# A change to a kernel

A Trainium2 kernel in raw Bass. Each change is traced through the code before it is run; then its result is given, and at the end why.

## The inputs

From the reference program:

~~~python
kernel_name = 'mk_conv_attn_hybrid_d2_conv_nchw256_r4_36733f'
~~~

The reference program's inputs, by name, type and shape:

~~~text
x: float32 [32, 64, 16, 16]
L0_conv_w1: float32 [576, 64]
L0_conv_b1: float32 [576]
L0_conv_w2: float32 [576, 64]
L0_conv_b2: float32 [576]
L0_conv_bias: float32 [64]
L1_attn_rotations: float32 [1, 64, 4, 4]
L1_attn_norm1_g: float32 [64]
L1_attn_norm1_b: float32 [64]
L1_attn_q_w: float32 [64, 64]
L1_attn_kv_w: float32 [64, 128]
L1_attn_norm2_g: float32 [64]
L1_attn_norm2_b: float32 [64]
L1_attn_fc1_w: float32 [64, 256]
L1_attn_fc1_b: float32 [256]
L1_attn_fc2_w: float32 [256, 64]
L1_attn_fc2_b: float32 [64]
L1_ffn_router_w: float32 [8, 64]
L1_ffn_w1: float32 [8, 682, 64]
L1_ffn_w2: float32 [8, 64, 682]
L1_ffn_w3: float32 [8, 682, 64]
~~~

## The kernel

This version passes the check below. Parts that the changes do not touch are left out, as marked.

~~~python
from contextlib import ExitStack
import concourse.bass as bass
from concourse import mybir
from concourse.bass import ds
P = 128
B, C, HH, WW = 32, 64, 16, 16
N = HH * WW
T = B * N
GB = 4
NG = B // GB
GT = GB * N
NJ = GT // P
HASHES, BUCKETS = 4, 8
M = HASHES * BUCKETS
HEADS = 8
DH = C // HEADS
DFF = 4 * C
NE = 8
HID = 682
CH = (HID + P - 1) // P
MT = 256
REG = T + MT
NT = (2 * T + NE * (MT - 1)) // MT
ROW = 2 * C + 2
# ... lines 25 to 30 stand in the diff
NU = CH // 2
W_SLOTS = 4
X_SLOTS = 8
MIX = 5
FIRST_ROUND = 1
ROUND_TILES = [0, 9, 8, 8, 8, 8, 8]
BURST_TILES = [(4, 5), (5, 5), (5, 5), (4, 5), (2, 9)]
MIXED = sum(ROUND_TILES)
ROUND_TILES.append(NT - MIXED)
ROUNDS = len(ROUND_TILES)
ROUND_OF = [r for r in range(ROUNDS) for _ in range(ROUND_TILES[r])]
# ... lines 42 to 45 left out
F32 = mybir.dt.float32
U32 = mybir.dt.uint32
AX = mybir.AxisListType
VW = C + HEADS
CONSTS = dict(ident=P, pair_mean=P, before=P, ones=P, descend=BUCKETS, head_of=HEADS, v_mask=2 * VW, batch_mean=M,
              region=NE * NJ, scan_keep=NE * (NJ + 1), k_rows=T // MT, k_full=T // MT, tile_no=1, tile_at=1,
              pad=2 * ROW)
SMALLS = dict(bias2=1, g1=1, b1=1, g2=1, b2=1, fc1_bias0=2, q_rot=C + M, kv=2 * C, fc1=DFF, fc2=2 * C, fc2_bias=C,
              router=2 * NE)
def places_of(table):
    at, n = {}, 0
    for name, wide in table.items():
        at[name] = (n, n + wide)
        n += wide
    return at, n
CONST_AT, NCONST = places_of(CONSTS)
SMALL_AT, NSMALL = places_of(SMALLS)
def hybrid_block(nc, x, consts, smalls, weights, out):
    with ExitStack() as ctx:
        def sb(name, shape, dt=F32):
            return ctx.enter_context(nc.sbuf_tensor(name, shape, dt))
        def ps(name, shape, dt=F32):
            return ctx.enter_context(nc.psum_tensor(name, shape, dt))
        def sem(name):
            return ctx.enter_context(nc.semaphore(name))
        rows = nc.dram_tensor("expert_rows", (NE * REG + MT, ROW), F32).ap()
# ... lines 72 to 77 left out
        ident = const_of("ident")
        pair_mean = const_of("pair_mean")
        before = const_of("before")
# ... lines 81 to 91 left out
        pad = const_of("pad").rearrange("p (h w) -> p h w", h=2)
        bias2 = small_of("bias2")
        g1 = small_of("g1")
        b1 = small_of("b1", C)
        g2 = small_of("g2")
        b2 = small_of("b2", C)
        fc1_bias0 = small_of("fc1_bias0")
        q_rot = small_of("q_rot")
        kv = small_of("kv", C)
        fc1_n = small_of("fc1")
# ... lines 102 to 105 left out
        fc1_bias = sb("fc1_bias", [P, 2])
        diag_g1 = sb("diag_g1", [C, C + 1])
        q_rot_s = sb("q_rot_s", [P, C + M])
        q_rot_bias = sb("q_rot_bias", [P, 2])
        k_aug = sb("k_aug", [C + 1, C])
        v_aug = sb("v_aug", [C + 1, VW])
        fc1_s = sb("fc1_s", [P, DFF])
# ... lines 113 to 185 left out
        pos = sb("pos", [P, NG, 2, NJ], U32)
        wtok = sb("wtok", [P, NJ, C])
        srow = sb("srow", [P, ROW_SLOTS, 2, NJ, ROW])
        cnt8 = sb("cnt8", [P, NE])
        over = sb("over", [P, NE, T // MT])
# ... lines 191 to 197 left out
        pad_row = sb("pad_row", [P, NE], U32)
        full = sb("full", [P, NE])
# ... lines 200 to 204 left out
        tile_expert = sb("tile_expert", [P, ROUNDS], U32)
        tile_row = sb("tile_row", [P, ROUNDS], U32)
        xin = sb("xin", [P, X_SLOTS, 2, ROW])
        wbuf = sb("wbuf", [P, W_SLOTS, WROW])
# ... lines 209 to 217 stand in the diff
        bk5 = ps("bk5", [P, 512])
        bk67 = ps("bk67", [P, 2, 512])
        bk6, bk7 = bk67[:, 0, :], bk67[:, 1, :]
        t_ps = bk0[:, :]
# ... lines 222 to 228 left out
        h1_ps = [bk12[:, 0, :], bk12[:, 1, :], bk34[:, 0, :]]
# ... lines 230 to 235 left out
        def xt_of(t):
            return h1_ps[1 if t - 1 in FIRST_IN else 0][:, 0:MT]
        def y_bank(t):
            return (bk7, bk0)[(BURST_END[t] - 1 - t) % 2]
        waited = sem("waited")
        consts_loaded = sem("consts_loaded")
        smalls_loaded = sem("smalls_loaded")
        setup_ready = sem("setup_ready")
        proj_ready = sem("proj_ready")
        pe_setup = sem("pe_setup")
        dve_setup = sem("dve_setup")
# ... lines 247 to 320 left out
        scattered = [sem(f"scattered{b}") for b in range(ROW_SLOTS)]
# ... lines 322 to 326 left out
        xin_loaded = [sem(f"xin_loaded{b}") for b in range(X_SLOTS)]
        w_loaded = [sem(f"w_loaded{b}") for b in range(W_SLOTS)]
        y_scattered = [sem(f"y_scattered{b}") for b in range(X_SLOTS)]
        xt_turned = sem("xt_turned")
        xs_ready = sem("xs_ready")
        h1_ready = sem("h1_ready")
        h3_ready = sem("h3_ready")
        silu_ready = sem("silu_ready")
        unit_ready = sem("unit_ready")
# ... lines 336 to 344 stand in the diff
            queue.dma_start(rows[ds(row, MT), :].rearrange("(h p) w -> p h w", h=2), pad).then_inc(pads_written, 16)
        @block.sync
        def _(sp):
            def load_x(a):
                sp.dma_start(xg[:, a % 2, :, :, :].rearrange("p s h w -> p s (h w)"), x_groups[a])\
                    .then_inc(x_loaded[a % 2], 16)
            load_x(0)
            sp.dma_start(const[:, :], consts).then_inc(consts_loaded, 16)
            sp.dma_start(small[:, :], smalls).then_inc(smalls_loaded, 16)
            load_x(1)
            def load_next_x(i):
                if i + 2 < NG:
                    sp.wait_ge(xn_ready, 2 * (i + 1))
                    sp.wait_ge(xres_ready, 2 * (i + 1))
                    load_x(i + 2)
            def write_pads(k):
                sp.wait_ge(pads_ready, 1)
                if k == PAD_STEPS:
                    write_pad(sp, NE * REG)
                for e in range(2 * k, min(2 * k + 2, NE)):
                    write_pad(sp, sp.value_load(pad_row[0:1, e:e + 1], min_val=0, max_val=NE * REG - MT))
            def load_weights(t):
                r = ROUND_OF[t]
                s = t - ROUND_AT[r]
                sp.wait_ge(sched_ready, r - FIRST_ROUND + 1)
                wait(sp, down_done, t - W_SLOTS + 1)
                expert = sp.value_load(tile_expert[s:s + 1, r:r + 1], min_val=0, max_val=NE - 1)
                sp.dma_start(wbuf[:, t % W_SLOTS, :], weights[ds(expert, 1)].rearrange("e p n -> (e p) n"))\
                    .then_inc(w_loaded[t % W_SLOTS], 16)
            def load_rows(t):
                r = ROUND_OF[t]
                s = t - ROUND_AT[r]
                if s == 0:
                    for b in range(ROW_SLOTS):
                        sp.wait_ge(scattered[b], 2 * NJ * 16 * ((r - b) // ROW_SLOTS + 1))
                if t == MIXED:
                    sp.wait_ge(pads_written, 16 * (NE + 1))
                wait(sp, y_scattered[t % X_SLOTS], 32 * (t // X_SLOTS))
                row = sp.value_load(tile_row[s:s + 1, r:r + 1], min_val=0, max_val=NE * REG)
                sp.dma_start(xin[:, t % X_SLOTS, :, :], rows[ds(row, MT), :].rearrange("(h p) w -> p h w", h=2))\
# ... lines 385 to 392 stand in the diff
                    load_rows(t)
            def burst(i, part):
                for t in range(*BURSTS[i, part]):
                    if PADS_AT <= t <= PADS_AT + PAD_STEPS:
                        write_pads(t - PADS_AT)
                    load_tile(t + W_SLOTS - 1)
            for i in range(MIX):
# ... lines 400 to 402 left out
            for t in range(W_SLOTS - 1):
                load_tile(t)
            for i in range(MIX, NG + 2):
                store_t2(i - 2)
# ... lines 407 to 414 stand in the diff
            g.memset(v_aug[0:C, C:VW], 0.0)
            g.memset(pooled[:, 1, C:C + 1], 1.0)
            g.memset(c_mhalf[:, :], -0.5)
            g.memset(xpad[:, :, :, :], 0.0)
            g.memset(hsum[:, :, :, :], 0.0)
            g.memset(n1[:, NJ, :], 1.0)
# ... lines 421 to 426 stand in the diff
            g.tensor_tensor(diag_g1[:, 0:C], ident[0:C, 0:C], g1[0:C, :].broadcast_to([C, C]), ALU.mult)
            rot = q_rot[:, C:C + M].rearrange("c (h n) -> c h n", h=HASHES)
            g.tensor_scalar(rot[:, :, BUCKETS // 2:], rot[:, :, 0:BUCKETS // 2], -1.0, None, ALU.mult)\
                .then_inc(setup_ready, 1)
            def group_rstd(a):
# ... lines 432 to 437 left out
                g.tensor_tensor(gshift[:, :], gneg[:, :], grstd[:, :], ALU.mult).then_inc(pool_step, 1)
# ... lines 439 to 464 left out
            def residual(c):
                pool.wait_ge(att_read, 2 * c + 2)
                pool.wait_ge(ut_ready, c + 1)
                wait(pool, t2_ready, c)
                g.tensor_tensor(x2t[:, :, :].rearrange("p j c -> p (j c)"),
                                u_tok[:, c % 2, :, :].rearrange("p j c -> p (j c)"),
# ... lines 471 to 477 stand in the diff
                    pool.wait_ge(dest_ready, d + 1)
                    pool.wait_ge(row_copied, d + 1)
                    pool.wait_ge(pos_ready, d + 1)
                    pool.sem_inc(waited, 1)
                k, j = m % 2, m // 2
                g.indirect_dma_start(
                    rows[0:NE * REG, :], bass.IndirectOffsetOnAxis(ap=pos[:, d, k, j:j + 1], axis=0),
                    srow[:, d % ROW_SLOTS, k, j, :], None).then_inc(scattered[d % ROW_SLOTS], 16)
            def scatter(d, first, n):
                for m in range(first, first + n):
# ... lines 488 to 496 stand in the diff
                        out[:, :],
                        bass.IndirectOffsetOnAxis(ap=xin[:, t % X_SLOTS, h, ROW - 1:ROW].bitcast(U32), axis=0),
                        yout[:, t % X_SLOTS, h, :], None, compute_op=ALU.add)\
                        .then_inc(y_scattered[t % X_SLOTS], 16)
            def burst(i, part, between):
                first, end = BURSTS[i, part]
                for t in range(first, end):
                    if t > first + 1:
                        scatter_results(t - 2)
                    between(t - first)
                scatter_results(end - 2)
                scatter_results(end - 1)
            def iteration(i, a=None, b=None, c=None, d=None, e=None):
                last = i == MIX - 1
# ... lines 511 to 522 left out
            def mixed_iteration(i, a=None, b=None, c=None, d=None):
                if i == MIX:
                    run(c, residual)
                    scatter(MIX - 4, 5, 3)
                    run(d, rstd3)
                    scatter(MIX - 4, 8, 8)
# ... lines 529 to 531 left out
                else:
                    run(a, group_rstd)
                    if i == MIX + 1:
                        scatter(MIX - 2, 8, 4)
                def in_first(k):
                    if k == 0:
                        run(c, rstd3)
                        if i == MIX + 1:
                            scatter(MIX - 2, 12, 4)
                    if k == 3 and i > MIX:
                        run(b, unit_sum)
                def in_second(k):
# ... lines 544 to 548 left out
                    if i == MIX:
# ... lines 550 to 555 left out
                    elif i < NG + 1 and k < 4:
# ... lines 557 to 560 left out
                if i == MIX:
                    run(d, row_destinations)
                    run(d, scatter, 0, 8)
                else:
                    run(c, row_destinations)
                    run(c, scatter, 0, 6 if i < NG + 1 else 16)
# ... lines 567 to 589 stand in the diff
                mm(gvar_ps, pair_mean, chvar[:, :], start=True, stop=True).then_inc(gvar_done, 1)
            def convolution(a, s):
# ... lines 592 to 598 stand in the diff
                    mm(o, xres[:, s, h0:h0 + 8, :], ident, start=True, stop=False, is_transpose=True)
                    for dy in range(3):
                        last = mm(o, hsum[:, s, h0 + dy:h0 + dy + 8, :], ident, start=False, stop=dy == 2, is_transpose=True)
                if s == 1:
                    last.then_inc(t_ready, 1)
            def turn_n1(a):
# ... lines 605 to 611 stand in the diff
            def rotate(b):
                pe.wait_ge(n1t_ready, b + 1)
                wait(pe, ssub_ready, 4 * b)
                for q in range(NJ // 2):
                    for par in range(2):
                        last = mm(bk12[q * M:(q + 1) * M, par, 0:P], half_of(par, q_rot_s)[:, C:C + M],
                                  half_of(par, n1t)[:, q * P:(q + 1) * P], start=True, stop=True)
                last.then_inc(rot_ready, 1)
            def queries(b):
                wait(pe, probt_ready, 4 * b)
                for f in range(2):
                    for par in range(2):
                        of_f = half_of(par, n1t).rearrange("c (b f t) -> c b f t", b=2, f=2)[:, :, f, :]
                        last = mm(bk34[f * C:(f + 1) * C, par, 0:2 * P].rearrange("c (b t) -> c b t", b=2),
                                  half_of(par, q_rot_s)[:, 0:C], of_f, start=True, stop=True)
                last.then_inc(q_ready, 1)
            def turn_rotated(b):
                pe.wait_ge(rott_ready, b + 1)
                wait(pe, att_read, 2 * b)
                for par in range(2):
                    last = turn(rot_ps[:, par * P:(par + 1) * P], rot_t[:, par, :], ident)
                last.then_inc(rot_turned, 1)
            def bucket_sums(b):
                pe.wait_ge(onehot_ready, b + 1)
                oh_v = onehot[:, :, :].rearrange("p (r q h) k -> p r q (h k)", r=2, q=4)
                for f in range(2):
                    for m in range(GB):
                        q = 2 * (m // 2) + f
                        mm(total_ps[M * m:M * (m + 1), :], batch_mean, n1[:, 2 * q + m % 2, :],
# ... lines 641 to 682 left out
            def turn_prob(b, p):
# ... lines 684 to 689 left out
                for a in range(4):
                    last = turn(bk34[:, p % 2, a * P:(a + 1) * P], prob[:, p, a, :], ident)
                last.then_inc(probt_turned, 1)
            def attend(b, p):
# ... lines 694 to 699 left out
                for bp in range(2):
                    m = 2 * (p // 2) + bp
                    for ch in range(2):
                        at = (2 * (p % 2) + bp) * (C + HEADS)
                        last = mm(bk5[:, at:at + 2 * (C + HEADS)].rearrange("p (r c) -> p r c", r=2),
                                  prob_t[:, p % 2, 2 * bp + ch, :],
                                  vblk[:, m, ch, :].unsqueeze(1).broadcast_to([P, 2, C + HEADS]),
                                  start=ch == 0, stop=ch == 1)
                last.then_inc(av_ready, 1)
            def turn_n2(c):
                pe.wait_ge(n2_ready, c + 1)
                wait(pe, lsub_ready, c)
                for q in range(NJ // 2):
                    last = turn(bk6[:, q * P:(q + 1) * P], n2[:, 2 * q:2 * q + 2, :].rearrange("p a c -> p (a c)"),
                                ident)
                last.then_inc(n2_turned, 1)
            def fc1(c, a):
                if a == 0:
                    pe.wait_ge(n2t_ready, c + 1)
# ... lines 719 to 725 stand in the diff
                    at = slice(par * C, (par + 1) * C)
                    mm(fc1_ps[par], fc1_s[at, a * P:(a + 1) * P], n2t[at, :], start=True, stop=True)\
                        .then_inc(fc1_ready, 1)
            def fc2(c, h):
                pe.wait_ge(hid_ready, 4 * c + 4)
                for q in range(2 * h, 2 * h + 2):
                    for par in range(2):
                        j = 2 * q + par
                        n = min(2, NJ - j)
                        for a in range(2):
                            last = mm(y_of(c)[:, j:j + n, :], hid[:, a, par, q * P:(q + 1) * P],
# ... lines 737 to 740 left out
            def turn_wtok(d):
                pe.wait_ge(wtok_ready, d + 1)
                pe.wait_ge(hid_ready, 4 * d + 4)
                for q in range(NJ // 2):
                    last = turn(bk6[:, q * P:(q + 1) * P],
                                wtok[:, 2 * q:2 * q + 2, :].rearrange("p a c -> p (a c)"), ident)
                last.then_inc(wt_turned, 1)
            def router(d):
                pe.wait_ge(wt_ready, d + 1)
                for q in range(NJ // 2):
                    at = q * 2 * NE
                    last = mm(bk6[:, at:at + WIDE].rearrange("p (r e) -> p r e", e=2 * NE),
                              wtok_t[:, q * P:(q + 1) * P],
                              router_t.unsqueeze(1).broadcast_to([P, WIDE // (2 * NE), 2 * NE]), start=True, stop=True)
                last.then_inc(router_ready, 1)
            def places(d):
# ... lines 757 to 763 stand in the diff
                mm(pos_ps, ones, passed[:, :, 0:NJ], start=False, stop=True)
                mm(bank[:, NE * NJ:NE * NJ + NE], ones, passed[:, :, NJ], start=True, stop=True)\
                    .then_inc(pos_counted, 1)
            def part_of_first(t):
                for first in (t, t - 1):
                    if first in FIRST_IN:
                        return FIRST_IN[first][1]
                return None
            def turn_rows(t):
                pe.wait_ge(xin_loaded[t % X_SLOTS], 16 * (t // X_SLOTS + 1))
                if t in FIRST_IN:
                    i, part = FIRST_IN[t]
                    pe.wait_ge(ssub_ready, 4 * min(i - 1 + part, NG))
                elif t - 1 not in FIRST_IN:
                    pe.wait_ge(silu_ready, NU * (t - 1) + 1)
                if part_of_first(t) == 0:
                    pe.wait_ge(rott_ready, min(FIRST_IN[t if t in FIRST_IN else t - 1][0], NG))
                for h in range(2):
                    last = turn(xt_of(t)[:, h * P:(h + 1) * P], xin[:, t % X_SLOTS, h, 0:2 * C], ident)
                last.then_inc(xt_turned, 1)
            def banks_free(t, q, i, part):
                if q == 0 and part == 0:
                    pe.wait_ge(ssub_ready, 4 * min(i - 1, NG))
# ... lines 787 to 789 left out
                if q == 1 and part == 0:
                    pe.wait_ge(rott_ready, min(i, NG))
                    pe.wait_ge(vblk_ready, min(i, NG))
                if q == 2 and part == 0:
                    pe.wait_ge(kblk_ready, min(i, NG))
                    pe.wait_ge(pooledt_ready, min(i, NG))
                if q == 0 and part == 1:
                    pe.wait_ge(ssub_ready, 4 * min(i, NG))
                    pe.wait_ge(lsub_ready, i - 1)
                if q == 1 and part == 1:
                    pe.wait_ge(probt_ready, 4 * min(i, NG))
# ... lines 801 to 807 stand in the diff
                    pe.wait_ge(t2_ready, i - 1)
                else:
                    pe.wait_ge(tok_ready, min(i + 1, NG))
                    pe.wait_ge(pos_read, i - 1)
            def up(t, q):
                if q == 0:
                    pe.wait_ge(xs_ready, t + 1)
                    pe.wait_ge(w_loaded[t % W_SLOTS], 16 * (t // W_SLOTS + 1))
                if t in FIRST_IN:
                    banks_free(t, q, *FIRST_IN[t])
                else:
                    pe.wait_ge(unit_ready, NU * (t - 1) + q + 1)
                for ch in ((1, 0) if q == NU - 1 else (0, 1)):
                    at = (2 * q + ch) * P
                    short = 2 * q + ch == CH - 1
                    for half, bank in enumerate((h1_ps[q], h3_ps[q])):
                        part = slice(half * C, (half + 1) * C)
                        n = P if short else MT
                        first = half * P if short else 0
                        last = mm(bank[:, ch * MT:ch * MT + n], wbuf[part, t % W_SLOTS, at:at + P],
                                  xs[part, t % 2, first:first + n], start=True, stop=True)
                        if ch == (0 if q == NU - 1 else 1):
                            last.then_inc((h1_ready, h3_ready)[half], 1)
# ... lines 831 to 856 stand in the diff
                    for q in range(NU):
                        up(t, q)
                    if first < t and t + 1 < end:
                        turn_rows(t + 1)
                    if t > first + 1:
                        turn_results(t - 2)
                    if t > first:
                        down(t - 1)
                down(end - 1)
                turn_results(end - 2)
            def iteration(i, a=None, b=None, c=None, d=None, e=None):
                run(c, attend, 2)
# ... lines 869 to 877 stand in the diff
                run(b, turn_pooled)
                run(b, keys)
                run(b, values)
                run(a, convolution, 0)
# ... lines 882 to 898 left out
            def mixed_iteration(i, a=None, b=None, c=None, d=None):
                if i == MIX:
# ... lines 901 to 965 left out
        def _(act):
# ... lines 967 to 978 left out
            def store_tokens(a):
# ... lines 980 to 982 left out
                f(tok[:, :, :], t_ps.rearrange("p (j c) -> p j c", j=NJ), ACT.Copy).then_inc(tok_ready, 1)
# ... lines 984 to 986 left out
            def store_n1t(a):
# ... lines 988 to 990 left out
                f(n1t[:, :], bk0[:, :], ACT.Copy).then_inc(n1t_ready, 1)
            def store_rotated(b):
                act.wait_ge(rot_ready, b + 1)
                wait(act, rot_turned, b)
                f(rot_t[:, :, :], bk12[:, :, 0:P], ACT.Identity, bias=q_rot_bias[:, 1:2]).then_inc(rott_ready, 1)
            def store_queries(b):
                act.wait_ge(q_ready, b + 1)
                wait(act, s_ready, 4 * b)
                f(qt[:, :, :], bk34[:, :, 0:2 * P], ACT.Identity, bias=q_rot_bias[:, 0:1]).then_inc(qt_ready, 1)
# ... lines 1000 to 1026 left out
            def store_n2t(c):
                act.wait_ge(n2_turned, c + 1)
                wait(act, fc1_ready, 4 * c)
                f(n2t[:, :], bk6, ACT.Copy).then_inc(n2t_ready, 1)
            def gelus(c, a):
                for par in range(2):
                    act.wait_ge(fc1_ready, 4 * c + 2 * a + par + 1)
                    wait(act, y_ready, c)
                    f(hid[:, a, par, :], fc1_ps[par], ACT.Gelu, bias=fc1_bias[:, a:a + 1]).then_inc(hid_ready, 1)
# ... lines 1036 to 1038 left out
            def store_wtok(c):
                act.wait_ge(wt_turned, c + 1)
                wait(act, router_ready, c)
                f(wtok_t[:, :], bk6, ACT.Copy).then_inc(wt_ready, 1)
            def copy_rows(c):
                act.wait_ge(wtok_ready, c + 1)
                wait(act, scattered[c % ROW_SLOTS], 2 * NJ * 16 * (c // ROW_SLOTS))
                for k in range(2):
                    ins = f(srow[:, c % ROW_SLOTS, k, :, 0:2 * C].rearrange("p j (a c) -> p j a c", a=2),
                            wtok[:, :, :].unsqueeze(2).broadcast_to([P, NJ, 2, C]), ACT.Copy)
# ... lines 1049 to 1052 left out
            def store_xs(t):
                act.wait_ge(xt_turned, t + 1)
                wait(act, h3_ready, NU * (t - 1))
                f(xs[:, t % 2, :], xt_of(t), ACT.Copy).then_inc(xs_ready, 1)
# ... lines 1057 to 1063 stand in the diff
                wait(act, unit_ready, n - NU + 1)
                if q < NU - 1:
                    f(silu[:, q, :], h1_ps[q], ACT.Silu).then_inc(silu_ready, 1)
                else:
                    f(silu[:, q, 0:MT], h1_ps[q][:, 0:MT], ACT.Silu)
                    f(silu[C:P, q, MT:MT + P], h1_ps[q][0:C, MT:MT + P], ACT.Silu)
                    act.wait_ge(h3_ready, n + 1)
                    f(silu[0:C, q, MT:MT + P], h3_ps[q][C:P, MT:MT + P], ACT.Silu).then_inc(silu_ready, 1)
            def burst(i, part, between):
                first, end = BURSTS[i, part]
                for t in range(first, end):
                    for q in range(NU):
                        silus(t, q)
                    if first < t and t + 1 < end:
                        store_xs(t + 1)
                    if t > first:
                        store_results(t - 1)
                    between(t - first)
                store_results(end - 1)
            def iteration(i, a=None, b=None, c=None, d=None, e=None):
                last = i == MIX - 1
# ... lines 1085 to 1111 left out
            def mixed_iteration(i, a=None, b=None, c=None, d=None):
# ... lines 1113 to 1160 left out
                store_xs(BURSTS[i, 1][0])
                store_xs(BURSTS[i, 1][0] + 1)
                burst(i, 1, in_second)
            ramp(iteration)
            mix(mixed_iteration)
        @block.vector
        def _(dve):
            v = nc.vector
# ... lines 1169 to 1186 stand in the diff
                def done(ins):
                    count[stage] += 1
                    ins.then_inc(step_sem[stage], 1)
                    dve.wait_ge(step_sem[stage], count[stage])
# ... lines 1191 to 1199 left out
            def channel_variances(a):
# ... lines 1201 to 1204 left out
                done(tt(dmean2[:, :], dmean[:, :], dmean[:, :], ALU.mult))
                tt(chvar[:, :], dmean2[:, :], mv[:, :, 1], ALU.add).then_inc(chvar_ready, 1)
            def pair_statistics(a):
                dve.wait_ge(gvar_done, a + 1)
                v.tensor_scalar(gvar[:, :], gvar_ps, EPS, None, ALU.add).then_inc(gvar_ready, 1)
                v.tensor_scalar(gneg[:, :], gmean_ps, -1.0, None, ALU.mult).then_inc(gvar_ready, 1)
# ... lines 1211 to 1218 left out
            def centre_tokens(done, src, ssum, cent, ready):
                done(v.tensor_reduce(ssum[:, :], src, AX.X, ALU.add))
                v.scalar_tensor_tensor(out=cent[:, :, :], in0=wide(ssum[:, :], C), scalar=-1.0 / C, in1=src,
                                       op0=ALU.mult, op1=ALU.add).then_inc(ready, 1)
# ... lines 1223 to 1225 left out
            def variance1(a):
# ... lines 1227 to 1229 left out
                v.tensor_scalar(vare1[:, 0, :], ssq1[:, :], 1.0 / C, EPS, ALU.mult, ALU.add).then_inc(vare1_ready, 1)
                v.tensor_scalar(vare1[:, 1, :], ssq1[:, :], (1.0 + EPS) / C, EPS * EPS, ALU.mult, ALU.add)\
                    .then_inc(vare1_ready, 1)
            def normalise1(a):
                dve.wait_ge(rr_ready, a + 1)
                wait(dve, pool_ready, a)
                tt(n1[:, 0:NJ, :], cent1[:, :, :], wide(rr[:, 1, :], C), ALU.mult).then_inc(n1_ready, 1)
            def normalise0(a):
                dve.wait_ge(rr_ready, a + 1)
                wait(dve, ut_ready, a - 1)
                tt(u[:, a % 2, :, :], cent1[:, :, :], wide(rr[:, 0, :], C), ALU.mult).then_inc(u_ready, 1)
# ... lines 1241 to 1250 left out
            def bucket_means(b):
# ... lines 1252 to 1258 left out
                v.scalar_tensor_tensor(out=pooled[:, 1, 0:C], in0=total_ps, scalar=empty[:, 0:1],
                                       in1=pooled[:, 0, 0:C], op0=ALU.mult, op1=ALU.add).then_inc(pooled_ready, 1)
# ... lines 1261 to 1271 left out
            def centre_scores(b, p):
# ... lines 1273 to 1277 left out
                tt(ssub[:, p, :, :], s_ps, wide(smax[:, p % 2, :], M), ALU.subtract).then_inc(ssub_ready, 1)
            def attended(b, s):
# ... lines 1280 to 1285 left out
                tt(att[:, s, :, :].rearrange("p j (h d) -> p j h d", d=DH), o, r, ALU.mult).then_inc(att_read, 1)
# ... lines 1287 to 1295 left out
            def centre2(b):
                v.scalar_tensor_tensor(out=cent2[:, :, :], in0=wide(ssum2[:, :], C), scalar=-1.0 / C, in1=x2[:, :, :],
                                       op0=ALU.mult, op1=ALU.add).then_inc(cent2_ready, 1)
            def variance2(c):
# ... lines 1300 to 1302 left out
                v.tensor_scalar(vare2[:, :], ssq2[:, :], 1.0 / C, EPS, ALU.mult, ALU.add).then_inc(vare2_ready, 1)
            def normalise2(c):
                dve.wait_ge(r2_ready, c + 1)
                wait(dve, n2_turned, c)
                tt(n2[:, :, :], cent2[:, :, :], wide(r2[:, :], C), ALU.mult).then_inc(n2_ready, 1)
# ... lines 1308 to 1314 left out
            def variance3(c):
# ... lines 1316 to 1318 left out
                v.tensor_scalar(vare3[:, :], ssq3[:, :], 1.0 / C, EPS, ALU.mult, ALU.add).then_inc(vare3_ready, 1)
            def normalise3(c):
# ... lines 1321 to 1323 left out
                tt(wtok[:, :, :], cent3[:, :, :], wide(r3[:, :], C), ALU.mult).then_inc(wtok_ready, 1)
# ... lines 1325 to 1344 left out
            def second_pick(d):
# ... lines 1346 to 1362 left out
                wait(dve, scattered[d % ROW_SLOTS], 2 * NJ * 16 * (d // ROW_SLOTS))
# ... lines 1364 to 1388 left out
            def schedule_counts(d):
# ... lines 1390 to 1398 left out
                step_done(v.scalar_tensor_tensor(out=adjust[:, :], in0=done_tiles[:, 1:NE + 1], scalar=1.0,
                                                 in1=full[:, :], op0=ALU.mult, op1=ALU.subtract))
                step_done(v.tensor_scalar(adjust[:, :], adjust[:, :], float(MT), float(REG), ALU.mult, ALU.add))
                step_done(v.tensor_tensor_scan(tiles_end[:, :], ones[:, 0:NE], tiles[:, :], 0.0, ALU.mult, ALU.add))
            def schedule_tiles(d):
                final = d == NG - 1
                n = float(ROUND_TILES[d])
                step_done(v.tensor_scalar(past[:, :], tiles_end[:, :], tile_no, None, ALU.is_le))
                step_done(tt(past_a[:, :], past[:, :], adjust[:, :], ALU.mult))
                step_done(v.tensor_reduce(n_past[:, :], past[:, :], AX.X, ALU.add))
                step_done(v.tensor_reduce(a_past[:, :], past_a[:, :], AX.X, ALU.add))
                step_done(v.scalar_tensor_tensor(out=row_at[:, :], in0=done_tiles[:, 0:1], scalar=float(MT),
                                                 in1=a_past[:, :], op0=ALU.mult, op1=ALU.add))
# ... lines 1412 to 1420 left out
            def gated(t, q):
                n = NU * t + q
# ... lines 1423 to 1426 left out
                if q < NU - 1:
                    tt(units[:, t % 2, q, :], h3_ps[q], silu[:, q, :], ALU.mult).then_inc(unit_ready, 1)
                else:
                    tt(units[:, t % 2, q, 0:MT], h3_ps[q][:, 0:MT], silu[:, q, 0:MT], ALU.mult)
                    tt(units[C:P, t % 2, q, MT:MT + P], h1_ps[q][C:P, MT:MT + P], silu[C:P, q, MT:MT + P], ALU.mult)
                    tt(units[0:C, t % 2, q, MT:MT + P], h3_ps[q][0:C, MT:MT + P], silu[0:C, q, MT:MT + P], ALU.mult)\
# ... lines 1433 to 1446 stand in the diff
                for t in range(first, end):
                    for q in range(NU):
                        gated(t, q)
                        if q < 2:
                            between(t - first, q)
                    if t > first + 1:
                        gate_out(t - 2)
                    between(t - first, 2)
                gate_out(end - 2)
# ... lines 1456 to 1461 stand in the diff
                run(d, centre3)
                run(b, normalise0)
                run(d, variance3)
                run(c, attended, 1)
# ... lines 1466 to 1488 left out
            def mixed_iteration(i, a=None, b=None, c=None, d=None):
                if i == MIX:
# ... lines 1491 to 1574 left out
DVE_SETUP = 2
def wait(engine, semaphore, value):
    if value > 0:
        engine.wait_ge(semaphore, value)
# ... lines 1579 to 1594 left out
def bursts():
    table = {}
    t = 0
    for i, (one, two) in zip(range(MIX, NG + 2), BURST_TILES):
        table[i, 0] = (t, t + one)
        table[i, 1] = (t + one, NT if i == NG + 1 else t + one + two)
        t += one + two
    return table
BURSTS = bursts()
BURST_END = {t: end for first, end in BURSTS.values() for t in range(first, end)}
PADS_AT = BURSTS[NG + 1, 1][0] + 1
PAD_STEPS = NE // 2
FIRST_IN = {first: at for at, (first, end) in BURSTS.items()}
def constants():
    import numpy as np
    p = np.arange(P)[:, None]
    n = np.arange(P)[None, :]
    h = np.arange(HEADS)
    t = {name: np.zeros((P, wide), np.float32) for name, wide in CONSTS.items()}
    t["ident"][:] = p == n
# ... lines 1615 to 1617 left out
    t["descend"][:] = BUCKETS - np.arange(BUCKETS)
    t["head_of"][:] = p % C // DH == h
    head = np.arange(2)[None, :, None] * 4 + p[:, :, None] // M
    t["v_mask"][:] = (head == np.append(np.arange(C) // DH, h)[None, None, :]).reshape(P, -1)
    t["batch_mean"][:] = 1.0 / N
    t["region"][:] = np.repeat(np.arange(NE) * REG, NJ)
    t["scan_keep"][:] = np.tile(np.arange(NJ + 1) > 0, NE)
    t["k_rows"][:] = np.arange(T // MT) * MT
    t["k_full"][:] = np.arange(1, T // MT + 1) * MT
    t["tile_no"][:] = p
    t["tile_at"][:] = p * MT
    pad = np.zeros((P, 2, ROW), np.float32)
    pad[:, :, ROW - 1] = (DUMP + np.arange(MT, dtype=np.uint32)).reshape(2, P).T.copy().view(np.float32)
    t["pad"][:] = pad.reshape(P, -1)
    return np.concatenate([t[name] for name in CONSTS], axis=1)
def packed_smalls(inputs):
    import numpy as np
    t = {name: np.zeros((P, wide), np.float32) for name, wide in SMALLS.items()}
    def twice(a):
        return np.concatenate([a, a], axis=0)
    def column(name):
        return np.asarray(inputs[name], np.float32).reshape(-1, 1)
    t["bias2"][:] = twice(column("L0_conv_bias"))
    t["g1"][:] = twice(column("L1_attn_norm1_g"))
    t["b1"][0:C] = column("L1_attn_norm1_b")
    t["g2"][:] = twice(column("L1_attn_norm2_g"))
    t["b2"][0:C] = column("L1_attn_norm2_b")
    t["fc1_bias0"][:] = np.asarray(inputs["L1_attn_fc1_b"]).reshape(2, P).T
    t["q_rot"][:, 0:C] = twice(np.asarray(inputs["L1_attn_q_w"]))
    rot = twice(np.asarray(inputs["L1_attn_rotations"])[0])
    t["q_rot"][:, C:C + M].reshape(P, HASHES, BUCKETS)[:, :, 0:BUCKETS // 2] = rot
    t["kv"][0:C] = inputs["L1_attn_kv_w"]
    t["fc1"][:] = twice(np.asarray(inputs["L1_attn_fc1_w"]))
    t["fc2"][:] = np.asarray(inputs["L1_attn_fc2_w"]).reshape(2, P, C).transpose(1, 0, 2).reshape(P, -1)
    t["fc2_bias"][:] = np.broadcast_to(np.asarray(inputs["L1_attn_fc2_b"])[None, :], (P, C))
    t["router"][0:C, 0:NE] = np.asarray(inputs["L1_ffn_router_w"]).T
    t["router"][C:P, NE:2 * NE] = np.asarray(inputs["L1_ffn_router_w"]).T
    return np.concatenate([t[name] for name in SMALLS], axis=1)
def packed_weights(inputs):
    import numpy as np
    w = np.zeros((NE, P, WROW), np.float32)
    full = (CH - 1) * P
    rest = HID - full
    w1 = np.asarray(inputs["L1_ffn_w1"]).transpose(0, 2, 1)
    w3 = np.asarray(inputs["L1_ffn_w3"]).transpose(0, 2, 1)
    w2 = np.asarray(inputs["L1_ffn_w2"]).transpose(0, 2, 1)
    w[:, 0:C, 0:full] = w1[:, :, 0:full]
    w[:, C:P, 0:full] = w3[:, :, 0:full]
    w[:, 0:C, full:full + rest] = w1[:, :, full:]
    w[:, 0:C, full + LAST:full + LAST + rest] = w3[:, :, full:]
    w[:, C:P, full:full + rest] = w3[:, :, full:]
    w[:, C:P, full + LAST:full + LAST + rest] = w1[:, :, full:]
    down = W2_AT + (CH - 1) * C
    w[:, :, W2_AT:down] = w2[:, 0:full].reshape(NE, CH - 1, P, C).transpose(0, 2, 1, 3).reshape(NE, P, -1)
    w[:, LAST:LAST + rest, down:down + C] = w2[:, full:]
    w[:, 0:rest, down + C:down + 2 * C] = w2[:, full:]
    return w
def kernel(**inputs):
    import numpy as np
    import concourse.bacc as bacc
    from concourse.bass_utils import run_bass_kernel_spmd
    nc = bacc.Bacc("TRN2", target_bir_lowering=False, num_devices=1)
    arrays = {"in_x": np.ascontiguousarray(inputs["x"]), "in_consts": constants(), "in_smalls": packed_smalls(inputs),
# ... lines 1681 to 1687 stand in the diff
    return np.ascontiguousarray(tokens.transpose(0, 2, 4, 5, 3, 1)).reshape(B, C, HH, WW)
~~~

## The check

Each version is built for the chip and then run in the instruction-level simulator with its race detector on. The run must end, and the outputs must be finite and agree with the reference within bounds. A version can fail by a data race, a semaphore race, a deadlock, NaN or inf, wrong values, a read of memory that it has not written, or a refusal by the build. The simulator fills memory that was never written with NaN and refuses most reads of bytes that still belong to an earlier tile.

## Change 1, to the kernel above

~~~diff
--- before.py
+++ after.py
@@ -25,6 +25,7 @@
 ROW_SLOTS = 2
 WIDE = 128
 DUMP = T
+SECOND = T + MT
 W2_AT = CH * P
 WROW = W2_AT + (CH + 1) * C
 LAST = C
@@ -209,9 +210,9 @@
         xs = sb("xs", [P, 2, MT])
         silu = sb("silu", [P, NU, 512])
         units = sb("units", [P, 2, NU, 512])
-        ysb = sb("ysb", [P, 2, MT])
-        ysum = sb("ysum", [P, 2, 2, C])
+        ysb = sb("ysb", [P, 2, P])
         yout = sb("yout", [P, X_SLOTS, 2, C])
+        zero = sb("zero", [P, NJ * C])
         bk0 = ps("bk0", [P, 512])
         bk12 = ps("bk12", [P, 2, 512])
         bk34 = ps("bk34", [P, 2, 512])
@@ -336,9 +337,10 @@
         down_done = sem("down_done")
         ysb_ready = sem("ysb_ready")
         y_turned = sem("y_turned")
-        ysum_ready = sem("ysum_ready")
         yout_ready = sem("yout_ready")
+        zero_ready = sem("zero_ready")
         t2_stored = sem("t2_stored")
+        summed = sem("summed")
         x_groups = x.rearrange("b c h w -> (b c) (h w)").rearrange("(g s p) n -> g p s n", g=NG, s=2)
         block = ctx.enter_context(nc.Block())
         def write_pad(queue, row):
@@ -385,8 +387,13 @@
                     .then_inc(xin_loaded[t % X_SLOTS], 16)
             def store_t2(c):
                 sp.wait_ge(t2_ready, c + 1)
+                if c == 0:
+                    sp.wait_ge(zero_ready, 1)
+                wait(sp, t2_stored, 32 * c)
                 sp.dma_start(out[c * GT:(c + 1) * GT, :].rearrange("(p j) c -> p (j c)", p=P),
                              t2_all[:, c, :, :].rearrange("p j c -> p (j c)")).then_inc(t2_stored, 16)
+                sp.dma_start(out[SECOND + c * GT:SECOND + (c + 1) * GT, :].rearrange("(p j) c -> p (j c)", p=P),
+                             zero[:, :]).then_inc(t2_stored, 16)
             def load_tile(t):
                 if t < NT:
                     load_weights(t)
@@ -407,8 +414,6 @@
                 burst(i, 0)
                 load_next_x(i)
                 burst(i, 1)
-            for b in range(X_SLOTS):
-                sp.wait_ge(y_scattered[b], 32 * ((NT - b + X_SLOTS - 1) // X_SLOTS))
         @block.gpsimd
         def _(pool):
             g = nc.gpsimd
@@ -421,6 +426,7 @@
             g.memset(rr[:, :, :], 0.0)
             g.memset(picked[:, :, 0:1], 0.0)
             g.memset(done_tiles[:, :], 0.0)
+            g.memset(zero[:, :], 0.0).then_inc(zero_ready, 1)
             pool.wait_ge(consts_loaded, 16)
             pool.wait_ge(smalls_loaded, 16)
             g.tensor_copy(diag_g1[:, C:C + 1], b1)
@@ -471,7 +477,7 @@
                                 att[:, :, :, :].rearrange("p s j c -> p (s j c)"), ALU.add).then_inc(x2t_ready, 1)
             def row_destinations(d):
                 wait(pool, scattered[d % ROW_SLOTS], 2 * NJ * 16 * (d // ROW_SLOTS))
-                g.iota(srow[:, d % ROW_SLOTS, :, :, ROW - 1].bitcast(U32), [[0, 2], [1, NJ]], base=d * GT,
+                g.iota(srow[:, d % ROW_SLOTS, :, :, ROW - 1].bitcast(U32), [[SECOND, 2], [1, NJ]], base=d * GT,
                        channel_multiplier=NJ).then_inc(dest_ready, 1)
             def scatter_row(d, m):
                 if m == 0:
@@ -488,9 +494,7 @@
                     scatter_row(d, m)
             def scatter_results(t):
                 pool.wait_ge(yout_ready, t + 1)
-                pool.wait_ge(t2_stored, 16 * min(ROUND_OF[t] + 1, NG))
-                if t > 0:
-                    pool.wait_ge(y_scattered[(t - 1) % X_SLOTS], 32 * ((t - 1) // X_SLOTS + 1))
+                pool.wait_ge(t2_stored, 32 * min(ROUND_OF[t] + 1, NG))
                 pool.sem_inc(waited, 1)
                 for h in range(2):
                     g.indirect_dma_start(
@@ -567,23 +571,34 @@
                 burst(i, 1, in_second)
             ramp(iteration)
             mix(mixed_iteration)
+            for b in range(X_SLOTS):
+                pool.wait_ge(y_scattered[b], 32 * ((NT - b + X_SLOTS - 1) // X_SLOTS))
+            for c in range(NG):
+                g.dma_start(out[c * GT:(c + 1) * GT, :].rearrange("(p j) c -> p (j c)", p=P),
+                            out[SECOND + c * GT:SECOND + (c + 1) * GT, :].rearrange("(p j) c -> p (j c)", p=P),
+                            accum_op=ALU.add).then_inc(summed, 16)
+            pool.wait_ge(summed, 16 * NG)
         @block.tensor
         def _(pe):
             mm = nc.tensor.matmul
             turn = nc.tensor.transpose
-            pe.wait_ge(setup_ready, 1)
-            mm(bk12[0:C + 1, 0, 0:2 * C], diag_g1[:, :], kv, start=True, stop=True)
-            for f in range(2):
-                mm(bk12[f * C:(f + 1) * C, 1, 2:3], q_rot[0:C, 0:C], b1, start=True, stop=True)
-            for q in range(4):
-                mm(bk12[q * M:(q + 1) * M, 1, 3:4], q_rot[0:C, C:C + M], b1, start=True, stop=True)
-            for a in range(2):
-                last = mm(bk12[:, 1, a:a + 1], fc1_n[0:C, a * P:(a + 1) * P], b2, start=True, stop=True)
-            last.then_inc(pe_setup, 1)
-            pe.wait_ge(dve_setup, DVE_SETUP)
+            def setup():
+                pe.wait_ge(setup_ready, 1)
+                mm(bk12[0:C + 1, 0, 0:2 * C], diag_g1[:, :], kv, start=True, stop=True)
+                for f in range(2):
+                    mm(bk12[f * C:(f + 1) * C, 1, 2:3], q_rot[0:C, 0:C], b1, start=True, stop=True)
+                for q in range(4):
+                    mm(bk12[q * M:(q + 1) * M, 1, 3:4], q_rot[0:C, C:C + M], b1, start=True, stop=True)
+                for a in range(2):
+                    last = mm(bk12[:, 1, a:a + 1], fc1_n[0:C, a * P:(a + 1) * P], b2, start=True, stop=True)
+                last.then_inc(pe_setup, 1)
+            def setup_done():
+                pe.wait_ge(dve_setup, DVE_SETUP)
             def pair_means(a):
                 wait(pe, n1t_ready, a)
                 pe.wait_ge(mean_ready, a + 1)
+                if a == 0:
+                    pe.wait_ge(consts_loaded, 16)
                 mm(gmean_ps, pair_mean, mv[:, :, 0], start=True, stop=True).then_inc(gmean_ready, 1)
             def pair_variances(a):
                 pe.wait_ge(chvar_ready, a + 1)
@@ -592,7 +607,7 @@
                 pe.wait_ge(conv_ready, a + 1)
                 pe.wait_ge(xres_ready, 2 * a + 2)
                 if a >= MIX:
-                    pe.wait_ge(ysum_ready, 2 * BURSTS[a, 0][1] - 2)
+                    pe.wait_ge(yout_ready, BURSTS[a, 0][1] - 1)
                 for f in range(2):
                     o = t_ps[:, (2 * s + f) * P:(2 * s + f + 1) * P]
                     h0 = f * HH // 2
@@ -605,7 +620,7 @@
                 pe.wait_ge(n1_ready, a + 1)
                 wait(pe, n1t_ready, a)
                 if a >= MIX:
-                    pe.wait_ge(ysum_ready, 2 * BURSTS[a, 1][1] - 2)
+                    pe.wait_ge(yout_ready, BURSTS[a, 1][1] - 1)
                 for q in range(NJ // 2):
                     last = turn(bk0[:, q * P:(q + 1) * P], n1[:, 2 * q:2 * q + 2, :].rearrange("p a c -> p (a c)"), ident)
                 last.then_inc(n1_turned, 1)
@@ -719,7 +734,7 @@
                 if a == 0:
                     wait(pe, pos_read, c - 1 if c + 2 == MIX else c)
                     if c + 2 > MIX:
-                        pe.wait_ge(ysum_ready, 2 * BURSTS[c + 1, 1][1])
+                        pe.wait_ge(yout_ready, BURSTS[c + 1, 1][1])
                 for par in range(2):
                     if a == 1:
                         pe.wait_ge(hid_ready, 4 * c + par + 1)
@@ -757,7 +772,7 @@
                 pe.wait_ge(passed_ready, d + 1)
                 wait(pe, pos_read, d)
                 if d + 3 >= MIX:
-                    pe.wait_ge(ysum_ready, 2 * BURSTS[max(d + 2, MIX), 0][1])
+                    pe.wait_ge(yout_ready, BURSTS[max(d + 2, MIX), 0][1])
                 bank = bk7
                 pos_ps = bank[:, 0:NE * NJ].rearrange("p (e j) -> p e j", e=NE)
                 mm(pos_ps, before, picked[:, :, 1:NJ + 1], start=True, stop=False)
@@ -801,7 +816,7 @@
                 if q == 2 and part == 1:
                     pe.wait_ge(att_read, 2 * min(i, NG))
             def y_banks_free(i, part):
-                wait(pe, ysum_ready, 2 * BURSTS[i, part][0])
+                wait(pe, yout_ready, BURSTS[i, part][0])
                 if part == 0:
                     pe.wait_ge(n1t_ready, min(i, NG))
                     pe.wait_ge(gvar_ready, 2 * min(i + 1, NG))
@@ -831,26 +846,20 @@
             def down(t):
                 if t in FIRST_IN:
                     y_banks_free(*FIRST_IN[t])
-                wait(pe, ysum_ready, 2 * (t - 1))
+                wait(pe, yout_ready, t - 1)
                 pe.wait_ge(unit_ready, NU * (t + 1))
-                for q in range(NU - 1):
-                    for ch in range(2):
-                        at = W2_AT + (2 * q + ch) * C
-                        mm(y_bank(t)[ch * C:(ch + 1) * C, 0:MT], wbuf[:, t % W_SLOTS, at:at + C],
-                           units[:, t % 2, q, ch * MT:(ch + 1) * MT], start=q == 0, stop=False)
-                for ch in range(2):
+                for chunk in range(CH):
+                    q, first = chunk // 2, chunk % 2 * MT
                     for half in range(2):
-                        at = W2_AT + (CH - 2 + ch * (1 + half)) * C
-                        first = MT if ch == 1 else half * P
-                        last = mm(y_bank(t)[half * C:(half + 1) * C, half * P:(half + 1) * P],
-                                  wbuf[:, t % W_SLOTS, at:at + C], units[:, t % 2, NU - 1, first:first + P],
-                                  start=False, stop=ch == 1)
+                        short = chunk == CH - 1
+                        at = W2_AT + (chunk + half * short) * C
+                        tokens = first + (0 if short else half * P)
+                        last = mm(y_bank(t)[half * C:(half + 1) * C, 0:P], wbuf[:, t % W_SLOTS, at:at + C],
+                                  units[:, t % 2, q, tokens:tokens + P], start=chunk == 0, stop=chunk == CH - 1)
                 last.then_inc(down_done, 1)
             def turn_results(t):
                 pe.wait_ge(ysb_ready, t + 1)
-                for h in range(2):
-                    last = turn(y_bank(t)[:, MT + h * P:MT + (h + 1) * P], ysb[:, t % 2, h * P:(h + 1) * P], ident)
-                last.then_inc(y_turned, 1)
+                turn(y_bank(t)[:, MT:MT + P], ysb[:, t % 2, :], ident).then_inc(y_turned, 1)
             def burst(i, part):
                 first, end = BURSTS[i, part]
                 for t in range(first, end):
@@ -869,9 +878,13 @@
                 run(c, attend, 3)
                 run(b, rotate)
                 run(a, pair_means)
+                if i == 0:
+                    setup()
                 run(b, queries)
                 run(b, turn_rotated)
                 run(a, pair_variances)
+                if i == 0:
+                    setup_done()
                 run(d, turn_wtok)
                 run(b, bucket_sums)
                 run(d, router)
@@ -1057,7 +1070,7 @@
             def store_results(t):
                 act.wait_ge(down_done, t + 1)
                 wait(act, y_turned, t - 1)
-                f(ysb[:, t % 2, :], y_bank(t)[:, 0:MT], ACT.Copy).then_inc(ysb_ready, 1)
+                f(ysb[:, t % 2, :], y_bank(t)[:, 0:P], ACT.Copy).then_inc(ysb_ready, 1)
             def silus(t, q):
                 n = NU * t + q
                 act.wait_ge(h1_ready, n + 1)
@@ -1169,18 +1182,19 @@
             tt = v.tensor_tensor
             def wide(col, n):
                 return col.unsqueeze(2).broadcast_to([col.shape[0], col.shape[1], n])
-            dve.wait_ge(consts_loaded, 16)
-            dve.wait_ge(smalls_loaded, 16)
-            v.tensor_scalar(fc1_s[:, :], fc1_n, g2, None, ALU.mult).then_inc(dve_setup, 1)
-            dve.wait_ge(setup_ready, 1)
-            v.tensor_scalar(q_rot_s[:, :], q_rot, g1, None, ALU.mult)
-            v.memset(v_aug[C:C + 1, C:VW], 1.0)
-            dve.wait_ge(pe_setup, 1)
-            v.tensor_copy(q_rot_bias[:, :], bk12[:, 1, 2:4])
-            v.tensor_copy(k_aug[:, :], bk12[0:C + 1, 0, 0:C])
-            v.tensor_copy(v_aug[:, 0:C], bk12[0:C + 1, 0, C:2 * C])
-            tt(fc1_bias[:, :], bk12[:, 1, 0:2], fc1_bias0, ALU.add).then_inc(dve_setup, 1)
-            dve.wait_ge(dve_setup, DVE_SETUP)
+            def setup():
+                dve.wait_ge(consts_loaded, 16)
+                dve.wait_ge(smalls_loaded, 16)
+                v.tensor_scalar(fc1_s[:, :], fc1_n, g2, None, ALU.mult).then_inc(dve_setup, 1)
+                dve.wait_ge(setup_ready, 1)
+                v.tensor_scalar(q_rot_s[:, :], q_rot, g1, None, ALU.mult)
+                v.memset(v_aug[C:C + 1, C:VW], 1.0)
+                dve.wait_ge(pe_setup, 1)
+                v.tensor_copy(q_rot_bias[:, :], bk12[:, 1, 2:4])
+                v.tensor_copy(k_aug[:, :], bk12[0:C + 1, 0, 0:C])
+                v.tensor_copy(v_aug[:, 0:C], bk12[0:C + 1, 0, C:2 * C])
+                tt(fc1_bias[:, :], bk12[:, 1, 0:2], fc1_bias0, ALU.add).then_inc(dve_setup, 1)
+                dve.wait_ge(dve_setup, DVE_SETUP)
             step_sem = dict(a=a_step, b=b_step, c=c_step, d=d_step)
             count = dict(a=0, b=0, c=0, d=0)
             def chained(stage):
@@ -1433,14 +1447,9 @@
                         .then_inc(unit_ready, 1)
             def gate_out(t):
                 dve.wait_ge(y_turned, t + 1)
-                halves = y_bank(t)[:, MT:2 * MT].rearrange("p (h a c) -> p h a c", h=2, a=2)
-                v.tensor_copy(ysum[:, t % 2, :, :], halves[:, :, 0, :]).then_inc(ysum_ready, 1)
-                dve.wait_ge(ysum_ready, 2 * t + 1)
-                tt(ysum[:, t % 2, :, :], halves[:, :, 1, :], ysum[:, t % 2, :, :], ALU.add).then_inc(ysum_ready, 1)
-                dve.wait_ge(ysum_ready, 2 * t + 2)
                 dve.wait_ge(xin_loaded[t % X_SLOTS], 16 * (t // X_SLOTS + 1))
                 wait(dve, y_scattered[t % X_SLOTS], 32 * (t // X_SLOTS))
-                tt(yout[:, t % X_SLOTS, :, :], ysum[:, t % 2, :, :],
+                tt(yout[:, t % X_SLOTS, :, :], y_bank(t)[:, MT:MT + P].rearrange("p (h c) -> p h c", h=2),
                    wide(xin[:, t % X_SLOTS, :, 2 * C], C), ALU.mult).then_inc(yout_ready, 1)
             def burst(i, part, between):
                 first, end = BURSTS[i, part]
@@ -1456,6 +1465,8 @@
                 gate_out(end - 1)
             def iteration(i, a=None, b=None, c=None, d=None, e=None):
                 run(a, channel_statistics)
+                if i == 0:
+                    setup()
                 run(c, centre_scores, 3)
                 run(c, attended, 0)
                 run(b, normalise1)
@@ -1681,7 +1692,7 @@
               "in_weights": packed_weights(inputs)}
     args = [nc.dram_tensor(name, a.shape, mybir.dt.from_np(a.dtype), kind="ExternalInput").ap()
             for name, a in arrays.items()]
-    out = nc.dram_tensor("out_0", (T + MT, C), F32, kind="ExternalOutput").ap()
+    out = nc.dram_tensor("out_0", (2 * T + MT, C), F32, kind="ExternalOutput").ap()
     hybrid_block(nc, *args, out)
     r = run_bass_kernel_spmd(nc, [arrays], core_ids=[0])
     tokens = np.asarray(r.results[0]["out_0"])[0:T].reshape(NG, P, GB // 2, 2, 2, C)
~~~

### Trace

1. The hunks, in the diff's order.
   - `SECOND = T + MT` is added.
   - `ysb` shrinks to [P, 2, P], `ysum` goes, `zero` [P, 512] arrives.
   - `ysum_ready` goes; `zero_ready` and `summed` arrive.
   - `store_t2` gains a wait and a second DMA on `t2_stored`; SP's closing waits on `y_scattered` go.
   - Pool gets a memset of `zero`; `iota` steps by SECOND over k.
   - `scatter_results` loses the wait on tile t-1 and counts `t2_stored` by 32.
   - Pool ends with waits, eight accumulating DMAs on `out` and a wait on `summed`.
   - PE and DVE setup move into iteration 0; `pair_means` gains `consts_loaded`.
   - PE's `ysum_ready` waits become `yout_ready` at half the count.
   - `down`, `turn_results`, `store_results` and `gate_out` use a new layout.
   - `out` has 2T+MT rows.

2. Space. `ysb` falls by 2·128·4 = 1024 bytes, `ysum` by 2·2·64·4 = 1024, and `zero` adds 8·64·4 = 2048. The net is zero.

3. Destination rows. T = 8192, MT = 256, SECOND = 8448. The iota gives k·8448 + d·1024 + 8p + j. The first is 0; for k=0 the last is 8191; for k=1 the range is 8448 to 16639. `out` has 16640 rows. The dump rows 8192 to 8447 lie between. Nothing is out of bounds, and each token pick has a row of its own.

4. Who initialises rows 8448 and up? `store_t2(c)` writes `zero` over group c. `zero` comes from Pool's `g.memset(zero...)` with `zero_ready`, and SP waits for it at c=0. The pool wait is `32 * min(ROUND_OF[t] + 1, NG)`. For round 1 it is 64, both DMAs of groups 0 and 1; for the last it is 256. Can one pair fill another's count? `wait(sp, t2_stored, 32 * c)` keeps pair c back until pair c-1 is complete, so 32(c+1) can only mean all of its 32 completions. This closes the semaphore question.

5. Could that SP wait hang? It depends only on DMAs already issued by SP. It adds no cycle.

6. The moved setup. DVE at i=0: `channel_statistics`, then `setup()`. PE: `pair_means(0)`, then `setup()`, `pair_variances(0)`, `setup_done()`. `pair_means(0)` needs `mean_ready` and `consts_loaded`. PE setup needs `setup_ready`, which Pool posts after its own memsets and its waits for SP's loads, without PE or DVE. DVE setup then gets `pe_setup`, posts `dve_setup` to 2 and goes on. PE's `pair_variances(0)` needs `chvar_ready`, which DVE posts after setup; PE has posted `pe_setup` by then. No cycle appears.

7. Did DVE's old wait on `setup_ready` protect `channel_statistics(0)`? The memsets shown cover v_aug, pooled, c_mhalf, xpad, hsum, n1, rr, picked, done_tiles and zero. The statistics produce `mv`, which is not in that list. The body of `channel_statistics` is left out, so nothing more can be shown. The setup writes bk12; PE does not write bk12 again before `setup_done`. `gmean_ps` is guarded by `n1t_ready`, the guard of bk0, though its declaration is left out.

8. `down`, by hand. CH = 6. Chunk 0: q=0, halves read units columns 0:128 and 128:256, weights at W2_AT. Chunk 3: q=1, first=256, columns 256:384 and 384:512. Chunk 4: q=2, columns 0:128 and 128:256, weight block 4, as the old last unit. Chunk 5: q=2, columns 256:384 for both halves, weight blocks 5 and 6, again as the old `ch == 1` case. Packed weights put w2's remainder at rows LAST onward in block 5 and rows 0 onward in block 6, matching the gated halves. Result: bank[half·64 + c, token].

9. Do two start flags in one bank spoil each other? The Trainium skill's PSUM page says the clear covers the bank over the quadrants written. Half 0 writes quadrants 0 and 1, half 1 writes 2 and 3. Each begins with its own start at chunk 0. The groups are independent.

10. Turning. `ysb` [128, 128] transposes to [token, half·64 + c] in columns 256:384. `gate_out` splits it as `(h c)` and multiplies by `xin[:, slot, h, 128]`; the rows were loaded as `(h p)`. Half h, partition p is token h·128+p in both. Values agree, and one PSUM input with one SBUF input is legal.

11. Bank reuse. `down(t)` waits `yout_ready` t-1, so tile t-2, within a burst the previous user of that bank, is read out. For t=2 that is 1, tile 0. The convolution wait was 2E-2, tiles up to E-2; now it is E-1, the same tiles. The fc1 and places waits go from 2E to E. `yout_ready` comes after `y_scattered`, which DVE already waited for in its order; slot t needs tile t-8 only, long since issued. No cycle.

12. The removed wait on tile t-1. For token rows each address gets one accumulate, so nothing is lost. What of pads? `pad` gives DUMP + 0..255 for every expert. Partial tiles of different experts, and the spare tiles at NE·REG, all name DUMP+0 and up, and now t-1 is not ordered with t. The DMA page of the Trainium skill warns that unsynchronised accumulates on the same bytes can lose additions. The pads carry zero rows and zero gates, and the host takes only `[0:T]`, so no result changes. As a race it is real at the address level. Whether the detector resolves indirect row addresses is not shown; the two halves of a tile, and the row scatters, were already unordered on one Pool queue over a declared common range.

13. The closing sum. Pool waits for every slot: b=0 needs 32·9, since NT = 71 gives nine tiles; b=7 needs 32·8. The last scatters had `t2_stored` 256. Then eight disjoint DRAM accumulates, issued from Pool, as the skill requires for accumulation, read SECOND rows that are complete. `summed` 128 closes them. The new end is ordered.

14. Weighing. Layout, counts, banks and setup order agree. The riskiest new access is the final accumulate from SECOND rows, closed by `pool.wait_ge(y_scattered[b], ...)`. The one open doubt is overlapping accumulates on dump rows, which would be met as a data race if row addresses are tracked across one queue. The forecast is a pass with that reservation.

Verdict before the run: it passes the check (chance of passing: 66 in 100).

### Result

The version was refused by the build.

~~~text
AssertionError: dma_start(accum_op=add): each DMA descriptor would accumulate 4096 source elements, over the DGE compute engine's limit of 2048 (NEURON_ISA_TPB_DMA_MAX_CCE_ELEMENT); on TRN2 such a descriptor aborts, hangs or returns wrong sums. Pass max_dma_last_dim=8192 (bytes) or smaller to split the rows.
  line 1696, in kernel: hybrid_block(nc, *args, out)
  line 417, in hybrid_block: @block.gpsimd
  line 577, in _: g.dma_start(out[c * GT:(c + 1) * GT, :].rearrange("(p j) c -> p (j c)", p=P),
~~~

## Trying a fix

The message refuses the closing `g.dma_start` on Pool because one descriptor would accumulate 4096 source elements, against a limit of 2048. Step 13 checks the order of these DMAs but not their descriptor size. Each covers one group: GT = 1024 rows of C = 64 floats, or 65536 elements. The view has 128 rows of 512, but both sides are contiguous DRAM, so those rows can merge; 65536 / 16 = 4096 matches one run split over the 16 engines. The line `accum_op=ALU.add` added by the change sets it off. A repair has to bound each descriptor. The argument named by the message, 8192 bytes, gives 2048 float32 elements and keeps eight DMAs and the count `16 * NG`. The other accumulating DMAs, in `scatter_results`, move rows of C = 64 elements, far below the limit. The zero store is a plain copy and accumulates nothing.

~~~diff
--- before.py
+++ after.py
@@ -577,5 +577,5 @@
                 g.dma_start(out[c * GT:(c + 1) * GT, :].rearrange("(p j) c -> p (j c)", p=P),
                             out[SECOND + c * GT:SECOND + (c + 1) * GT, :].rearrange("(p j) c -> p (j c)", p=P),
-                            accum_op=ALU.add).then_inc(summed, 16)
+                            accum_op=ALU.add, max_dma_last_dim=8192).then_inc(summed, 16)
             pool.wait_ge(summed, 16 * NG)
         @block.tensor
~~~

The cap of 8192 bytes divides 65536 elements into 32 pieces of 2048, the limit itself, and leaves addresses and semaphore counts alone. The build stopped in the Pool block, so the PE, ACT and DVE changes have not yet been built. The main risk is the removed wait on tile t-1: padded tiles of neighbouring turns accumulate on the same dump rows, which may now appear as a data race. A pass is somewhat more likely than not. Chance of passing: 66 in 100.

The patched version failed with a data race.

~~~text
RaceCondition: Single-core race (core 0)
READ(out_0) without proper synchronization with prior op WRITE(out_0) that updates y_scattered2 to 224, but this READ only waited on y_scattered2 >= 192. Both are SDMA packets (numbered per (queue, engine) ring, over the whole run, in the order their producers registered them): prior is packet #229 on SWDGE queue 0 (qPoolDynamic) engine 3; current is packet #232 on SWDGE queue 0 (qPoolDynamic) engine 0: different SDMA engines of one queue, and nothing but a waited semaphore orders packets across engines. Remedy: wait the earlier DMA's semaphore before issuing the later one, or keep every packe [cut]
[cut]
~~~

### A second try, on top of the first

The first fault is gone: the build accepts the closing DMAs, and the race left open by step 12 now shows. A count of 224 on `y_scattered2` is 32 · 7, the end of tile 50 in slot 2; the 192 waited for is tile 42. The READ is likely that of a later tile's accumulate. Dump rows are shared: `pad` writes DUMP + 0..255 behind every expert, so partial and spare tiles name the same rows, and engines 3 and 0 have no order. The change removed the wait on tile t-1 that ordered them. Only tiles from MIXED = 49 may hold pads, since `load_rows` waits `pads_written` there first; mixed tiles hold token rows, each with its own address. The wait is needed for `t > MIXED` alone. Separate dump rows would need a larger `out` and per-tile pads.

~~~diff
--- before.py
+++ after.py
@@ -496,4 +496,6 @@
                 pool.wait_ge(yout_ready, t + 1)
                 pool.wait_ge(t2_stored, 32 * min(ROUND_OF[t] + 1, NG))
+                if t > MIXED:
+                    pool.wait_ge(y_scattered[(t - 1) % X_SLOTS], 32 * ((t - 1) // X_SLOTS + 1))
                 pool.sem_inc(waited, 1)
                 for h in range(2):
~~~

From tile 50 on, each tile's accumulates follow the full completion of the tile before, so all dump-row accesses form one chain; tile 50 is complete at 224 before tile 51 issues. The awaited DMAs were issued earlier by Pool, so no cycle arises, and the next use of that slot is issued after the wait. The mixed tiles stay free of it. What remains is the closing sum, which has not yet run; its waits cover every slot. Chance of passing: 86 in 100.

The patched version passed the check.

The run confirms that the cap is accepted and that waits for `t > MIXED` suffice in the simulator; it settles nothing about the chip. The race message names neither the rows nor the reading tile, so the dump rows and a later tile as the reader are inferred; the pass, with the mixed tiles still unordered, fits them. The patch cures both faults but takes back part of the change: the previous tile is awaited again from tile 50 to 70, full tiles included. Reading "only tiles from MIXED" off `load_rows` and `ROUND_TILES` rests on left-out scheduling lines. The merging of rows is likewise inferred.

## Why change 1 failed

Two rules decide the case. The Trainium skill's page on DMA bandwidth and descriptors gives a CCE maximum of 2048 elements on trn2, and the build applies it to every descriptor of an accumulating DMA. Before the change the only printed accumulates were those of `scatter_results`, whose rows hold 64 elements. `max_dma_last_dim=8192`, in bytes, brings the fp32 pieces down to 2048.

The second rule is that, as the message puts it, nothing but a waited semaphore orders packets across engines, and that page warns that an accumulate reads its destination and writes it later, so another write landing in between is lost. Before the change, the wait on `y_scattered[(t - 1) % X_SLOTS]` kept each tile's accumulates behind those of the tile before.

The trace in hindsight. Step 13 went wrong. It took "eight disjoint DRAM accumulates, issued from Pool, as the skill requires for accumulation" as enough, and checked order and issuing engine but never the size of a descriptor. The printed shapes give the length of the contiguous run, and the DMA page gives both the split over up to 16 engines and the CCE maximum. The written row of 512 elements would have been safe only if the rows stayed separate.

The other counts hold on a recount: 71 tiles, six chunks, and 32·9 and 32·8 for the first and last slots.

Step 12 found the second fault and left open whether the detector would see it; the race after the first fix, with the pass after the second, indicates that it does. Its comparison with the two halves of a tile misleads, because halves name different rows, while tiles of different experts share dump rows. Step 14 called the final accumulate "the riskiest new access" but weighed only its order, and forecast a pass over a race that step 12 had called real. The patched version still lets tiles share the dump rows, but in sequence.

To carry over. When a change adds a DMA with `accum_op`, compute the elements per descriptor after contiguous rows are merged and split over 16 engines, not from the written row length, and compare the result with the limit of 2048. When it removes a wait between accumulating scatters, check the padding rows as well as the real ones for a shared address.
